# A change to a kernel

A Trainium2 kernel in raw Bass. Each change is traced through the code before it is run; then its result is given, and at the end why.

## The inputs

From the reference program:

~~~python
kernel_name = 'mk_flamingo_gated_d2_seqx_r4_a7a548'
~~~

The reference program's inputs, by name, type and shape:

~~~text
x: float32 [16, 256, 256]
ctx_1024: float32 [16, 256, 256]
g_xattn: float32 [2]
g_ffn: float32 [2]
L0_xattn_igate_w: float32 [8, 768]
L0_xattn_igate_b: float32 [8]
L0_xattn_fgate_w: float32 [8, 768]
L0_xattn_fgate_b: float32 [8]
L0_xattn_ln_scale: float32 [256]
L0_ffn_W_fc: float32 [1024, 256]
L0_ffn_b_fc: float32 [1024]
L0_ffn_A_fc: float32 [16, 256]
L0_ffn_B_fc: float32 [1024, 16]
L0_ffn_W_proj: float32 [256, 1024]
L0_ffn_b_proj: float32 [256]
L0_ffn_A_proj: float32 [16, 1024]
L0_ffn_B_proj: float32 [256, 16]
L1_xattn_Wq: float32 [256, 256]
L1_xattn_Wkv: float32 [256, 512]
L1_xattn_Wc: float32 [256, 256]
L1_ffn_router_w: float32 [256, 8]
L1_ffn_router_b: float32 [8]
L1_ffn_w1: float32 [8, 256, 512]
L1_ffn_b1: float32 [8, 512]
L1_ffn_w2: float32 [8, 512, 256]
L1_ffn_b2: float32 [8, 256]
L1_ffn_sw1: float32 [2, 256, 512]
L1_ffn_sb1: float32 [2, 512]
L1_ffn_sw2: float32 [2, 512, 256]
L1_ffn_sb2: float32 [2, 256]
~~~

## The kernel

This version passes the check below. Parts that the changes do not touch are left out, as marked.

~~~python
from contextlib import ExitStack
import numpy as np
import concourse.bass as bass
from concourse import mybir
from concourse.alu_op_type import AluOpType as ALU
F32 = mybir.dt.float32
F32R = mybir.dt.float32r
BF16 = mybir.dt.bfloat16
ACT = mybir.ActivationFunctionType
AX = mybir.AxisListType
RMAX = bass.bass_isa.ReduceOp.max
P = 128
# ... lines 13 to 21 left out
def after(engine, semaphore, value):
    if not isinstance(value, int) or value > 0:
        engine.wait_ge(semaphore, value)
def alone(engine, semaphore, value, passed):
    if not isinstance(value, int) or value > 0:
        engine.wait_ge(semaphore, value)
        engine.sem_inc(passed, 1)
def cleared_semaphores(nc, ctx, prefix):
# ... lines 30 to 32 left out
    def semaphore(name):
# ... lines 34 to 36 left out
class Chain:
    def __init__(self, engine, semaphore, per, passed=None):
        self.engine, self.semaphore, self.per, self.passed = engine, semaphore, per, passed
    def begin(self, n):
        self.base, self.step = n * self.per, 0
    def __call__(self, instruction):
        self.step += 1
        assert self.step <= self.per
        instruction.then_inc(self.semaphore, 1)
        if self.passed is None:
# ... lines 47 to 66 stand in the diff
    J = S // P
    LO = 32
    HALF = P // 2
class FirstInputs:
    def __init__(self, nc, ctx, sem, ctx_in, ctx_t, ln_scale, ln_s, m_dram):
        S, D, H, J = Mlstm.S, Mlstm.D, Mlstm.H, Mlstm.J
# ... lines 73 to 118 left out
        def sb(name, shape, dt=F32R):
            return ctx.enter_context(nc.sbuf_tensor("b_" + name, shape, dt))
        self.R, self.D, self.FF = rank, 256, w_fc_t.shape[2]
        self.KD, self.KF = self.D // P, self.FF // P
        self.G = 2 * rank
        self.WIDE = self.D + self.G
# ... lines 125 to 163 left out
        last = self.up[2 * G:3 * G, self.up_kept[i]]
# ... lines 165 to 184 left out
    LAST = 2
    def __init__(self, nc, ctx, sem, tok_all, ident, m_dram):
        B, S, H, J = Mlstm.B, Mlstm.S, Mlstm.H, Mlstm.J
        def sb(name, shape):
            return ctx.enter_context(nc.sbuf_tensor("ar_" + name, shape, F32))
# ... lines 190 to 207 left out
        H, S, LO = Mlstm.H, Mlstm.S, Mlstm.LO
        for at, dst, placed in ((0, self.f, f_placed), (LO, self.gate_i, i_placed)):
# ... lines 210 to 234 left out
        step = Chain(dve, self.scan, 2)
# ... lines 236 to 239 left out
        step(dve.scalar_tensor_tensor(out=log_f, in0=f, scalar=0.0, in1=small, op0=ALU.min, op1=ALU.subtract))
# ... lines 241 to 255 left out
        rows, done = ((self.a, self.a_done), (self.thr, self.thr_done))[i]
# ... lines 257 to 272 left out
    B, S, H, J = Mlstm.B, Mlstm.S, Mlstm.H, Mlstm.J
# ... lines 274 to 277 left out
        sem = cleared_semaphores(nc, ctx, "a_")
        first = FirstInputs(nc, ctx, sem, ctx_in, ctx_t, ln_scale, lora.ln_s, m_dram)
        rows = GateRows(nc, ctx, sem, tok_all, ident, m_dram)
# ... lines 281 to 285 left out
    B, S, D, H, J, LO, HALF = Mlstm.B, Mlstm.S, Mlstm.D, Mlstm.H, Mlstm.J, Mlstm.LO, Mlstm.HALF
    T = 2 * J
    TOK = T * P
    STEPS = B // 2
    WARM = 2
    R, G = lora.R, lora.G
    with ExitStack() as ctx:
        def sb(name, shape, dt=F32):
            return ctx.enter_context(nc.sbuf_tensor("ag_" + name, shape, dt))
        def bank(name, shape):
            return ctx.enter_context(nc.psum_tensor("ag_" + name, shape, F32))
        sem = cleared_semaphores(nc, ctx, "ag_")
# ... lines 298 to 321 left out
        padded, up_padded, down_hi_done, down_lo_done = sem("padded"), sem("up_padded"), sem("down_hi_done"), sem("down_lo_done")
# ... lines 323 to 565 left out
    B, S, D, H, DH, J = Mlstm.B, Mlstm.S, Mlstm.D, Mlstm.H, Mlstm.DH, Mlstm.J
    SCALE = float(DH) ** -0.5
    W = S + P
    R = 2
# ... lines 570 to 580 left out
        def sb(name, shape, dt=F32):
            return ctx.enter_context(nc.sbuf_tensor("a_" + name, shape, dt))
# ... lines 583 to 617 left out
        b_zt_done, b_zt_hi_done, b_zt_lo_done = [sem(f"b_{k}") for k in ("zt_done", "zt_hi_done", "zt_lo_done")]
# ... lines 619 to 893 left out
    J, S, D, H = 2, 256, 256, 16
# ... lines 895 to 900 left out
        def sb(name, shape, dt=F32):
            return ctx.enter_context(nc.sbuf_tensor("c_" + name, shape, dt, side="right"))
        J, S, D = self.J, self.S, self.D
        self.ctx_t, self.parts = t["ctx_t"], (t["wq"], t["wk"], t["wv"], t["wc"])
# ... lines 905 to 925 left out
    D, FF, G, WIDE = lora.D, lora.FF, lora.G, lora.WIDE
    T = 4
    TOK = T * P
    CHUNKS = x_all.shape[1] // T
    KD, KF = D // P, FF // P
# ... lines 931 to 933 left out
    LAST = T - 1
    HT = lora.late_hn.shape[1]
    with ExitStack() as ctx:
        def sb(name, shape, dt=F32):
            return ctx.enter_context(nc.sbuf_tensor("b_" + name, shape, dt))
        def bank(name, shape):
            return ctx.enter_context(nc.psum_tensor("b_" + name, shape, F32))
        sem = cleared_semaphores(nc, ctx, "b_")
# ... lines 942 to 958 left out
        z_done, zt_done, zt_hi_done, zt_lo_done = sem("z_done"), sem("zt_done"), sem("zt_hi_done"), sem("zt_lo_done")
        low_done, low_hi_done, low_lo_done = sem("low_done"), sem("low_hi_done"), sem("low_lo_done")
        padded, sums_done, low2_kept = sem("padded"), sem("sums_done"), sem("low2_kept")
# ... lines 962 to 964 left out
        gelu_hi = sem("gelu_hi")
# ... lines 966 to 978 left out
        S = attn.S
# ... lines 980 to 1184 left out
            def before_last(n):
                split_zt(n + 1, range(0, 1))
                dve.wait_ge(x_added, 3 * T)
                for j in range(AT):
                    dve.bn_stats(a_stats[:, j, :], x_all[:, j, :]).then_inc(a_stats_done, 1)
                split_zt(n + 1, range(1, KD))
                for j in range(AT):
                    dve.wait_ge(a_stats_done, j + 1)
                    dve.bn_aggr(a_mv[:, j, :], a_stats[:, j, :]).then_inc(a_mv_done, 1)
                split_low(n + 1)
                low_weight(0, 1)
                keep_low2(n)
                low_weight(1, 0)
                first_norm(range(attn.J))
                gelus(n + 1)
# ... lines 1200 to 1365 left out
            outputs_last(CHUNKS - 1)
class RoutedRows:
# ... lines 1368 to 1378 stand in the diff
        self.banks = [ctx.enter_context(nc.psum_tensor(f"d_bank{i}", [P, 512], F32)) for i in range(self.EARLY)]
        self.zt_hi, self.zt_lo = [[self.tokens(u, part) for u in range(2)] for part in range(2)]
    def tokens(self, u, part):
        return self.e_hi[u][:].rearrange("p (k c t) -> p k c t", k=2, c=self.KD)[:, part]
def phase_attention(nc, x_all, ident, half_neg, attn, routed):
    B, S, D, H = 16, 256, 256, 16
# ... lines 1385 to 1387 left out
    PAIRS = H // 2
    K_MAX = K3 + 2
    OSLOT = 32
    QUAD = P // OSLOT
    QUADS = H // QUAD
    R = 3
# ... lines 1394 to 1399 left out
    with ExitStack() as ctx:
        def sb(name, shape, dt=F32):
            return ctx.enter_context(nc.sbuf_tensor("c_" + name, shape, dt))
        sem = cleared_semaphores(nc, ctx, "c_")
# ... lines 1404 to 1440 left out
        z_done, zt_done, zt_hi_done, zt_lo_done = sem("z_done"), sem("zt_done"), sem("zt_hi_done"), sem("zt_lo_done")
# ... lines 1442 to 1457 left out
        d_stats, d_mv, d_rstd = sb("d_stats", [P, routed.TILES, 6]), sb("d_mv", [P, routed.TILES, 2]), sb("d_rstd", [P, routed.TILES])
# ... lines 1459 to 1463 left out
            def load(n):
                after(sync, ct_lo_done, n - 1)
                sync.dma_start(c_raw[n % CR][:], ctx_t[:, :, n * S:(n + 1) * S]).then_inc(c_loaded[n % CR], 16)
# ... lines 1467 to 1621 left out
        def _(dve):
# ... lines 1623 to 1672 left out
            def routed_stats(some):
# ... lines 1674 to 1676 left out
                for t in some:
                    dve.wait_ge(d_stats_done, t + 1)
                    dve.bn_aggr(d_mv[:, t, :], d_stats[:, t, :]).then_inc(d_mv_done, 1)
# ... lines 1680 to 1686 stand in the diff
                dve.tensor_tensor(routed.zt_lo[r], d_zt_ps[r], routed.zt_hi[r], ALU.subtract).then_inc(d_zt_lo_done, 1)
# ... lines 1688 to 1939 left out
def moe_sizes(x_all, router_w, w2_in):
    class S:
        D, E, NE, FF = 256, router_w.shape[2], w2_in.shape[0], w2_in.shape[2] * P
        TILES = x_all.shape[1]
        T = 2
        TOK = T * P
        CHUNKS = TILES // T
        KD, KF = D // P, FF // P
# ... lines 1948 to 1960 stand in the diff
            return ctx.enter_context(nc.sbuf_tensor("d_" + name, shape, dt))
# ... lines 1962 to 1973 stand in the diff
            w2_hi, w2_lo = sb("w2_hi", [P, S.E, S.KF, S.D], F32R), sb("w2_lo", [P, S.E, S.KF, S.D], F32R)
            s1_hi, s1_lo = routed.w1_hi, routed.w1_lo
# ... lines 1976 to 1978 left out
            banks = routed.banks + [ctx.enter_context(nc.psum_tensor(f"d_bank{i}", [P, 512], F32)) for i in range(routed.EARLY, 8)]
            z_in_loaded = [sem(f"z_in_loaded{u}") for u in range(2)]
            e_loaded = [sem(f"e_loaded{u}") for u in range(2)]
        route = moe_route(nc, S, M, ctx, sem, x_all, tanh_g, ident, half_neg, routed, w1_in, router_b, b1_in, w2_in, z_rows, zt_kept)
        experts = moe_experts(nc, S, M, ctx, sem, route, ident, passed, w1_in, w2_in, b2_in, z_rows, y_rows, zt_kept)
        combine = moe_combine(nc, S, M, sem, route, experts, x_all, tanh_g, zt_kept, y_rows, out)
        block = ctx.enter_context(nc.Block())
        @block.sync
        def _(sync):
            route.sync(sync)
            experts.sync(sync)
            combine.sync(sync)
        @block.gpsimd
# ... lines 1992 to 1998 stand in the diff
            experts.scalar(act)
            combine.scalar(act)
# ... lines 2001 to 2010 left out
def moe_route(nc, S, M, ctx, sem_of, x_all, tanh_g, ident, half_neg, routed, w1_in, router_b, b1_in, w2_in, z_rows, zt_kept):
    E, NE, KD, KF, FF, D, T, TOK, TOP = S.E, S.NE, S.KD, S.KF, S.FF, S.D, S.T, S.TOK, S.TOP
    TILES, CHUNKS = S.TILES, S.CHUNKS
    HR, GR = 3, 4
# ... lines 2015 to 2018 left out
    PT = 2 * T
    GT = 4 * T
# ... lines 2021 to 2025 left out
    def sb(name, shape, dt=F32):
        return ctx.enter_context(nc.sbuf_tensor("dr_" + name, shape, dt))
    def sem(name):
# ... lines 2029 to 2035 stand in the diff
            return routed.tokens(u, part)
        return M.w2_hi[:, TURNED_AT[u], KD * part:KD * part + KD, :]
    def turned_all(engine, u):
        engine.wait_ge(zt_stored[u], 32 * ((CHUNKS - 1 - u) // ZR + 1))
        engine.wait_ge(gates_done, CHUNKS)
# ... lines 2041 to 2050 left out
    mean_var, rstd = [sb(f"mean_var{u}", [P, PT, 2]) for u in range(NR)], [sb(f"rstd{u}", [P, PT]) for u in range(NR)]
    gates, top = sb("gates", [P, GT, E]), sb("top", [P, GT, 8])
    top_i, top_f = sb("top_i", [P, GT, 8], mybir.dt.uint32), sb("top_f", [P, GT, TOP])
# ... lines 2054 to 2073 stand in the diff
        return M.banks[(n * KF + m) % HR] if isinstance(n, int) and n < MID else M.banks[m]
    def y_bank(n, u):
        return M.banks[7 if isinstance(n, int) and n < MID else 6 + u][:].rearrange("p (t d) -> p t d", t=T)
# ... lines 2077 to 2080 left out
    z_done, zt_done, zt_hi_done, zt_lo_done = sem("z_done"), sem("zt_done"), sem("zt_hi_done"), sem("zt_lo_done")
    gates_done, both_done, rank_done, pos_done, pos_kept = sem("gates_done"), sem("both_done"), sem("rank_done"), sem("pos_done"), sem("pos_kept")
    route, ranked = sem("route"), sem("ranked")
    hid_done, gelu_hi, gelu_full, gelu_lo = sem("hid_done"), sem("gelu_hi"), sem("gelu_full"), sem("gelu_lo")
    y_done, x_added = sem("y_done"), sem("x_added")
    scattered = [sem(f"scattered{i}") for i in range(2)]
# ... lines 2087 to 2093 stand in the diff
    ALL_SPLITS = list(SPLITS.values()) + [2, 3]
    def on_sync(sync):
        for dst, src in ((b1[:], b1_in), (rb[:], router_b.partition_broadcast(P))):
            sync.dma_start(dst, src).then_inc(small_loaded, 16)
        sync.dma_start(w2_raw, w2_in[E]).then_inc(shared_loaded, 16)
# ... lines 2099 to 2107 left out
        def load(n):
            sync.wait_ge(zt_stored[n % ZR], 32 * (n // ZR + 1))
            if n >= DIRECT + 2:
# ... lines 2111 to 2117 stand in the diff
                sync.dma_start(z_rows[bass.ds(row, TOK), :].rearrange("(t p) d -> p t d", p=P), zeros[:]).then_inc(padded, 16)
        for r in range(2):
# ... lines 2120 to 2136 left out
        at = [sync.value_load(M.tiles_at[:, 1, u:u + 1], min_val=0, max_val=(E + 1) * S.ROWS - TOK) for u in range(2)]
# ... lines 2138 to 2140 left out
        for u in range(2):
            sync.dma_start(M.z_in[u][:], z_rows[bass.ds(at[u], TOK), :].rearrange("(t p) d -> p t d", p=P)).then_inc(M.z_in_loaded[u], 16)
        for u in range(ZR):
            sync.wait_ge(zt_stored[u], 32 * ((CHUNKS - 1 - u) // ZR + 1))
    def on_gpsimd(pool):
        def rstds(q):
            pool.wait_ge(mv_done, PT * (q + 1))
            pool.tensor_scalar(rstd[q % NR][:], mean_var[q % NR][:, :, 1], LN_EPS, None, ALU.add).then_inc(var_eps, 1)
            pool.wait_ge(var_eps, q + 1)
            pool.tensor_tensor(rstd[q % NR][:], rstd[q % NR][:], half_neg[:, 0:PT], ALU.pow).then_inc(rstd_done, 1)
        def scatter(i):
# ... lines 2152 to 2167 stand in the diff
        pool.iota(expert[:], pattern=[[1, E]], base=0, channel_multiplier=0, allow_small_or_imprecise_dtypes=True)
        pool.iota(M.count[:], pattern=[[S.ROWS, E]], base=0, channel_multiplier=0, allow_small_or_imprecise_dtypes=True)
        pool.iota(base[:], pattern=[[S.ROWS, E + 1]], base=0, channel_multiplier=0, allow_small_or_imprecise_dtypes=True)
        pool.iota(tile_no[:], pattern=[[1, S.PAIR_TILES]], base=0, channel_multiplier=0, allow_small_or_imprecise_dtypes=True)
        pool.wait_ge(pool_ready, 1)
        pool.affine_select(out=above[:, 0, :], in_=above[:, 0, :], compare_op=ALU.is_gt, fill=0.0, base=0,
                           pattern=[[1, P]], channel_multiplier=-1).then_inc(pool_ready, 1)
        rstds(2)
        for h in range(CHUNKS):
            if h == 2:
                scatter(0)
            if PT * (h + 3) < TILES:
                rstds(h + 3)
            if h >= 2 and PT * (h - 2) < TILES:
                for i in range(max(1, PT * (h - 2)), PT * (h - 1)):
                    scatter(i)
    def on_scalar(act, turn_experts):
# ... lines 2185 to 2234 left out
    def on_vector(dve, turn_experts):
# ... lines 2236 to 2253 left out
        def hidden(n, m):
            dve.wait_ge(gelu_hi, n * KF + m + 1)
            dve.wait_ge(gelu_full, n * KF + m + 1)
            dve.tensor_tensor(g_lo[n % 2][:, m, :], g_full[:, m % GR, :], g_hi[n % 2][:, m, :], ALU.subtract).then_inc(gelu_lo, 1)
        def output(n):
# ... lines 2259 to 2265 stand in the diff
            step(dve.tensor_tensor(gates[:], gates_ps[g % 2][:, :, 1, :],
                                   rb[:].rearrange("p (a e) -> p a e", a=1).broadcast_to([P, GT, E]), ALU.add))
            step(dve.tensor_tensor(gates[:], gates_ps[g % 2][:, :, 0, :], gates[:], ALU.add))
            for t in range(GT):
                ins = dve.max(top[:, t, :], gates[:, t, :])
            step(ins)
            for t in range(GT):
                ins = dve.max_index(top_i[:, t, :], top[:, t, :], gates[:, t, :])
# ... lines 2274 to 2279 stand in the diff
                                   top_f[:].rearrange("p t (k a) -> p t k a", a=1).broadcast_to([P, GT, TOP, E]), ALU.is_equal))
            after(dve, rank_done, g - 1)
            dve.tensor_tensor(both[g % 2][:, 0:GT, :], pick[:, :, 0, :], pick[:, :, 1, :], ALU.add).then_inc(both_done, 1)
# ... lines 2283 to 2292 left out
        chain = Chain(dve, last, 48)
        chain.begin(0)
        def count_tiles():
            dve.tensor_copy(pad_i[:, 0:E], M.count[0:1, :]).then_inc(pads_done, 1)
            dve.tensor_copy(pad_i[:, E:E + 1], base[0:1, E:E + 1]).then_inc(pads_done, 1)
# ... lines 2298 to 2300 left out
            chain(dve.tensor_scalar(tiles[:], tiles[:], ROUND, ROUND, ALU.add, ALU.subtract))
            chain(dve.tensor_copy(ends[:, 0:1], zero1[:, 0:1]))
# ... lines 2303 to 2330 stand in the diff
        def split_first(u):
            dve.wait_ge(first_hi, 2 * (u + 1))
# ... lines 2333 to 2337 left out
        for done in (stats_done, mv_done, z_done):
            dve.sem_inc(done, PT)
# ... lines 2340 to 2348 left out
        for h in range(CHUNKS):
# ... lines 2350 to 2378 left out
            if h == 8:
                count_tiles()
# ... lines 2381 to 2387 stand in the diff
                place_tiles(range(E // 2, E))
                write_tables()
        turn_experts(dve)
        output(CHUNKS - 1)
    def on_tensor(pe, turn_experts):
# ... lines 2393 to 2487 left out
        first = MID + 2
        loops = (CHUNKS - 1 - first) // 2
# ... lines 2490 to 2499 left out
    stage = Stage()
    stage.sync, stage.gpsimd, stage.scalar, stage.vector, stage.tensor = on_sync, on_gpsimd, on_scalar, on_vector, on_tensor
    stage.small_loaded, stage.scattered, stage.split_lo, stage.tables_done = small_loaded, scattered, split_lo, tables_done
    stage.gelu_lo, stage.y_done, stage.x_added, stage.exp_done, stage.den, stage.diff = gelu_lo, y_done, x_added, exp_done, den, diff
    return stage
def moe_experts(nc, S, M, ctx, sem_of, route, ident, passed, w1_in, w2_in, b2_in, z_rows, y_rows, zt_kept):
    E, KD, KF, FF, D, T, TOK = S.E, S.KD, S.KF, S.FF, S.D, S.T, S.TOK
    HR, AHEAD = 4, 2
    ORDER = (("load_w", 3), ("begin", 1), ("split_w", 2), ("load", 4), ("turn_in", 2), ("first", 1), ("second", 0))
    def sem(name):
        return sem_of("e_" + name)
    def one(name, shape, dt=F32):
        return ctx.enter_context(nc.sbuf_tensor(f"de_{name}", shape, dt))
    def sb(name, shape, dt=F32):
        return [one(f"{name}{u}", shape, dt) for u in range(2)]
# ... lines 2515 to 2520 stand in the diff
    first_kept = one("first_kept", [P, 2 * KD * TOK], F32R)
# ... lines 2522 to 2527 left out
    z_loaded, w_loaded = [sem(f"z_loaded{u}") for u in range(2)], [sem(f"w_loaded{u}") for u in range(2)]
    stored = [sem(f"stored{u}") for u in range(2)]
    w_hi_done, w_lo_done = sem("w_hi_done"), sem("w_lo_done")
    zt_done, zt_hi_done, zt_lo_done = sem("zt_done"), sem("zt_hi_done"), sem("zt_lo_done")
# ... lines 2532 to 2537 stand in the diff
        return 16 * (i // 2) if isinstance(i, int) else 8 * (i - u)
    def prepared(i):
        return isinstance(i, int) and i < AHEAD
    def turned_before(i):
        return isinstance(i, int) and i == 0
    def turn_act(act, i=0, u=0):
        act.wait_ge(zt_done, i + 1)
# ... lines 2545 to 2549 left out
    def turn_pe(pe, i=0, u=0):
# ... lines 2551 to 2558 left out
        mm.then_inc(zt_done, 1)
    def on_sync(sync):
        def load_w(i, u):
            if prepared(i):
                return
            if isinstance(i, int) and i < 2 * AHEAD:
                sync.wait_ge(route.split_lo, E)
            after(sync, w_lo_done, i - 3)
            e = sync.value_load(M.tiles_at[:, 0, bass.ds(i, 1)], min_val=0, max_val=E - 1)
            sync.dma_start(w_raw[u][:], w1_in[bass.ds(e, 1)].rearrange("e p f -> p (e f)")).then_inc(w_loaded[u], 16)
# ... lines 2569 to 2575 stand in the diff
                    load_kept(n)
            if isinstance(i, int) and i == AHEAD:
                sync.dma_start(s1_raw, w1_in[S.NE - 1, :, 0:KD * FF].rearrange("p (c f) -> p c f", c=KD)).then_inc(last_loaded, 16)
                load_kept(0)
# ... lines 2580 to 2593 stand in the diff
            alone(pool, gelu_lo, KF * (i - 1), passed)
            pool.tensor_copy(bias[u][:], w_raw[u][:, KD * FF:KD * FF + KF]).then_inc(w_hi_done, 1)
# ... lines 2596 to 2609 stand in the diff
            for e in range(E + 1, S.NE):
                pool.tensor_tensor(shared, shared, out_bias[:, e, :], ALU.add).then_inc(bias_shared, 1)
                pool.wait_ge(bias_shared, e - E)
            pool.tensor_scalar(shared, shared, 1.0 / (S.NE - E), None, ALU.mult).then_inc(bias_shared, 1)
            pool.wait_ge(bias_shared, S.NE - E)
            add_bias(range(E // 2))
        def add_bias(some):
# ... lines 2617 to 2623 stand in the diff
                turn_act(act, i, u)
        def gelu(i, u, m):
            act.wait_ge(hid_done, KF * i + m + 1)
            after(act, gelu_lo, KF * (i - 1) + m + 1)
            if m == 0:
                if prepared(i):
                    act.wait_ge(route.gelu_lo, KF * S.CHUNKS)
                    act.wait_ge(route.y_done, S.CHUNKS - 1 + i)
# ... lines 2632 to 2634 left out
        def begin(i, u):
            gelu(i, u, 0)
        def first(i, u):
            for m in range(1, KF):
                gelu(i, u, m)
            if isinstance(i, int) and i == LAST_TILE - 1:
                act.wait_ge(last_loaded, 16)
                act.activation(M.s1_hi[:], s1_raw, ACT.Copy).then_inc(last_hi, 1)
        pipeline(act, S.PAIR_TILES, ORDER, {"begin": begin, "turn_in": turn_in, "first": first})
# ... lines 2644 to 2681 stand in the diff
                turn_pe(pe, i, u)
# ... lines 2683 to 2689 left out
        def begin(i, u):
            pe.wait_ge(zt_lo_done, i + 1)
            if prepared(i):
                pe.wait_ge(route.split_lo, E)
            else:
                pe.wait_ge(w_lo_done, i - 1)
            hidden(i, u, 0)
        def first(i, u):
            for m in range(1, KF):
                hidden(i, u, m)
        def second(i, u):
            e = pe.value_load(M.tiles_at[:, 0, bass.ds(i, 1)], min_val=0, max_val=E - 1)
            if prepared(i):
                pe.wait_ge(route.split_lo, E + 2)
                pe.wait_ge(route.x_added, S.CHUNKS - 1 + i)
            after(pe, y_copied, i - 1)
            pe.wait_ge(gelu_lo, KF * (i + 1))
            for t in range(T):
                cols = slice(t * P, (t + 1) * P)
                for m in range(KF):
                    hi, lo = [w[:, bass.ds(e, 1), m, :].rearrange("p e f -> p (e f)") for w in (M.w2_hi, M.w2_lo)]
                    mm = three_passes(pe, y_ps[u][:, t, :], (g_hi[u][:, m, cols], g_lo[u][:, m, cols]), (hi, lo), m == 0, m == KF - 1)
            mm.then_inc(y_done, 1)
        pipeline(pe, S.PAIR_TILES, ORDER, {"begin": begin, "turn_in": turn_in, "first": first, "second": second})
    stage = Stage()
    stage.sync, stage.gpsimd, stage.scalar, stage.vector, stage.tensor = on_sync, on_gpsimd, on_scalar, on_vector, on_tensor
    stage.turn_act, stage.turn_dve, stage.turn_pe = turn_act, turn_dve, turn_pe
    stage.kept_at, stage.kept_loaded, stage.stored, stage.last_lo = kept_at, kept_loaded, stored, last_lo
    stage.gelu_lo, stage.y_done, stage.y_copied = gelu_lo, y_done, y_copied
    return stage
def moe_combine(nc, S, M, sem_of, route, experts, x_all, tanh_g, zt_kept, y_rows, out):
    E, NE, KD, KF, FF, D, T, TOK, TOP = S.E, S.NE, S.KD, S.KF, S.FF, S.D, S.T, S.TOK, S.TOP
    CHUNKS = S.CHUNKS
    HR, GR = 4, 4
    RR = 4
    HEAD = 3
    LAST = CHUNKS - 1
    def sem(name):
        return sem_of("c_" + name)
# ... lines 2729 to 2731 left out
    rows = [M.w2_lo[:, u].bitcast(F32) for u in range(RR)]
    hid = M.banks[0:HR]
    y = [M.banks[6 + u][:].rearrange("p (t d) -> p t d", t=T) for u in range(2)]
    gathered = [sem(f"gathered{u}") for u in range(RR)]
    x_stored, prob_done = sem("x_stored"), sem("prob_done")
    hid_done, gelu_hi, gelu_full, gelu_lo = sem("hid_done"), sem("gelu_hi"), sem("gelu_full"), sem("gelu_lo")
    y_done, weighed, x_added = sem("y_done"), sem("weighed"), sem("x_added")
# ... lines 2739 to 2744 stand in the diff
            if n >= HEAD + 2:
                sync.wait_ge(hid_done, KF * (n - 1))
            sync.dma_start(kept[n].bitcast(F32), zt_kept[n].rearrange("p k t -> p (k t)")).then_inc(kept_loaded[n % 2], 16)
        def store(n):
            sync.wait_ge(x_added, n + 1)
            sync.dma_start(out_tiles[:, T * n:T * (n + 1), :], x_all[:, T * n:T * (n + 1), :]).then_inc(x_stored, 16)
# ... lines 2751 to 2777 stand in the diff
        for n in range(CHUNKS):
            for m in range(KF):
# ... lines 2780 to 2784 left out
                act.activation(g_hi[n % 2][:, m, :], hid[m % HR][:, 0:TOK], ACT.Gelu, bias=b1[:, NE - 1, m:m + 1]).then_inc(gelu_hi, 1)
    def on_vector(dve):
        chain = Chain(dve, prob_done, 4)
        chain.begin(0)
        def probabilities():
            second = M.prob[:, :, 1:2].rearrange("p t a -> p (t a)")
            first = M.prob[:, :, 0:1].rearrange("p t a -> p (t a)")
            dve.wait_ge(route.exp_done, 1)
# ... lines 2793 to 2796 left out
        def hidden(n):
            for m in range(KF):
                dve.wait_ge(gelu_hi, n * KF + m + 1)
# ... lines 2800 to 2806 stand in the diff
            dve.scalar_tensor_tensor(out=xs, in0=rows[n % RR][:, t * TOP + k, :], scalar=M.prob[:, T * n + t, k:k + 1], in1=xs,
                                     op0=ALU.mult, op1=ALU.add).then_inc(weighed, 1)
# ... lines 2809 to 2812 left out
        def outputs_last(t):
            dve.wait_ge(weighed, T * TOP * CHUNKS)
# ... lines 2815 to 2837 left out
    def on_tensor(pe):
# ... lines 2839 to 2868 left out
        loops = (CHUNKS - HEAD) // 2
# ... lines 2870 to 2874 left out
        for n in range(HEAD + 2 * loops, CHUNKS + 1):
            if n < CHUNKS:
# ... lines 2877 to 2883 stand in the diff
        stored = ctx.enter_context(nc.semaphore("stored"))
# ... lines 2885 to 2887 left out
        def _(sync):
            for c in range(4):
                sync.dma_start(ov[:, 8 * c:8 * c + 8, :], x_all[:, 8 * c:8 * c + 8, :]).then_inc(stored, 16)
            sync.wait_ge(stored, 64)
def flamingo_kernel(nc, t, out, phases="ABCD"):
    with ExitStack() as ctx:
        x_all = ctx.enter_context(nc.sbuf_tensor("x_all", [P, 32, 256], F32))
        tanh_g = ctx.enter_context(nc.sbuf_tensor("tanh_g", [P, 4], F32))
        ident = ctx.enter_context(nc.sbuf_tensor("ident", [P, P], F32))
        half_neg = ctx.enter_context(nc.sbuf_tensor("half_neg", [P, 8], F32))
        passed = ctx.enter_context(nc.semaphore("passed"))
# ... lines 2899 to 2957 left out
~~~

## The check

Each version is built for the chip and then run in the instruction-level simulator with its race detector on. The run must end, and the outputs must be finite and agree with the reference within bounds. A version can fail by a data race, a semaphore race, a deadlock, NaN or inf, wrong values, a read of memory that it has not written, or a refusal by the build. The simulator fills memory that was never written with NaN and refuses most reads of bytes that still belong to an earlier tile.

## Change 1, to the kernel above

~~~diff
--- before.py
+++ after.py
@@ -47,20 +47,20 @@
             self.engine.wait_ge(self.semaphore, self.base + self.step)
         else:
             alone(self.engine, self.semaphore, self.base + self.step, self.passed)
-def pipeline(engine, count, order, parts, head=3):
+def pipeline(engine, count, order, parts, head=3, per=2):
     offsets = [offset for _, offset in order]
-    loops = (count - max(offsets) - head) // 2
+    loops = (count - max(offsets) - head) // per
     def step(n, u):
         for name, offset in order:
             if name in parts and not (isinstance(n, int) and not 0 <= n + offset < count):
-                parts[name](n + offset, (u + offset) % 2)
+                parts[name](n + offset, (u + offset) % per)
     for n in range(-max(offsets), head):
-        step(n, n % 2)
+        step(n, n % per)
     with engine.Fori(0, loops) as i:
-        for k in range(2):
-            step(2 * i + (head + k), (head + k) % 2)
-    for n in range(head + 2 * loops, count - min(offsets)):
-        step(n, n % 2)
+        for k in range(per):
+            step(per * i + (head + k), (head + k) % per)
+    for n in range(head + per * loops, count - min(offsets)):
+        step(n, n % per)
 class Mlstm:
     B, S, D, H = 16, 256, 256, 8
     DH = D // H
@@ -1368,11 +1368,13 @@
     TILES = 4
     EARLY = 3
     E, KD, FF = 8, 2, 512
+    D = 256
+    WIDE = D + 2
     def __init__(self, nc, ctx, router_w, w1_in):
         def sb(name, shape, dt=F32R):
             return ctx.enter_context(nc.sbuf_tensor("d_" + name, shape, dt))
         self.router_w, self.w1_in = router_w, w1_in[self.E, :, 0:self.KD * self.FF].rearrange("p (c f) -> p c f", c=self.KD)
-        self.z = sb("z0", [P, self.TILES, 256], F32)
+        self.z = sb("z0", [P, self.TILES, self.WIDE], F32)
         self.w1_hi, self.w1_lo = sb("sw1_hi", [P, self.KD, self.FF]), sb("sw1_lo", [P, self.KD, self.FF])
         self.rw = sb("rw", [P, self.KD, 2, self.E])
         self.e_hi = [sb(f"e_hi{u}", [P, self.KD * self.FF]) for u in range(2)]
@@ -1680,7 +1682,7 @@
             def routed_norm(some):
                 dve.wait_ge(d_rstd_done, 1)
                 for t in some:
-                    dve.tensor_scalar(routed.z[:, t, :], x_all[:, t, :], d_mv[:, t, 0:1], d_rstd[:, t:t + 1],
+                    dve.tensor_scalar(routed.z[:, t, 0:D], x_all[:, t, :], d_mv[:, t, 0:1], d_rstd[:, t:t + 1],
                                       ALU.subtract, ALU.mult).then_inc(d_z_done, 1)
             def routed_lo(r):
                 dve.wait_ge(d_zt_hi_done, r + 1)
@@ -1948,13 +1950,15 @@
         TOP = 2
         ROWS = (TILES + T) * P
         PAIR_TILES = TOP * TILES // T + E - 1
+        WIDE = RoutedRows.WIDE
+        PAIRS = TOP * TILES * P
     return S
 class Stage:
     pass
 def phase_moe(nc, x_all, tanh_g, ident, half_neg, passed, routed, router_w, router_b, w1_in, b1_in, w2_in, b2_in, out):
     S = moe_sizes(x_all, router_w, w2_in)
-    z_rows = nc.dram_tensor("d_z_rows", [(S.E + 1) * S.ROWS, S.D], F32, kind="Internal").ap()
-    y_rows = nc.dram_tensor("d_y_rows", [S.PAIR_TILES * S.TOK, S.D], F32, kind="Internal").ap()
+    z_rows = nc.dram_tensor("d_z_rows", [(S.E + 1) * S.ROWS, S.WIDE], F32, kind="Internal").ap()
+    y_rows = nc.dram_tensor("d_y_rows", [S.PAIRS + S.TOP * S.TOK, S.D], F32, kind="Internal").ap()
     zt_kept = nc.dram_tensor("d_zt_kept", [S.CHUNKS, P, 2, S.KD * S.TOK], F32, kind="Internal").ap()
     with ExitStack() as ctx:
         def sb(name, shape, dt=F32):
@@ -1962,12 +1966,12 @@
         sem = cleared_semaphores(nc, ctx, "d_")
         class M:
             prob = sb("prob", [P, S.TILES, S.TOP])
-            pos = sb("pos", [P, S.TILES, S.TOP], mybir.dt.int32)
+            tile_expert = sb("tile_expert", [P, S.PAIR_TILES])
             count = sb("count", [P, S.E])
             tiles_at = sb("tiles_at", [1, 2, S.PAIR_TILES], mybir.dt.int32)
             half_tanh = sb("half_tanh", [P, 1])
             b1 = sb("b1", [P, S.NE, S.KF])
-            z_in = [sb(f"z_in{u}", [P, S.T, S.D]) for u in range(2)]
+            z_in = [sb(f"z_in{u}", [P, S.T, S.WIDE]) for u in range(2)]
             e_raw = [sb(f"e_raw{u}", [P, S.KD * S.FF + S.KF]) for u in range(2)]
             e_hi, e_lo = routed.e_hi, [sb(f"e_lo{u}", [P, S.KD * S.FF], F32R) for u in range(2)]
             e_bias = [sb(f"e_bias{u}", [P, S.KF]) for u in range(2)]
@@ -1992,7 +1996,6 @@
         def _(pool):
             route.gpsimd(pool)
             experts.gpsimd(pool)
-            combine.gpsimd(pool)
         @block.scalar
         def _(act):
             route.scalar(act, experts.turn_act)
@@ -2029,7 +2032,12 @@
         return sem_of("r_" + name)
     MID = CHUNKS // 2
     def z_tile(i):
+        return z_row(i)[:, 0:D]
+    def z_row(i):
         return routed.z[:, i, :] if i < routed.TILES else z[:, i - routed.TILES, :]
+    def z_cols(first, count, col):
+        tiles = routed.z[:, first:first + count] if first < routed.TILES else z[:, first - routed.TILES:first - routed.TILES + count]
+        return tiles[:, :, col:col + 1]
     TURNED_AT = (None, None, 4, 5, 6, 7)
     def tokens_at(u, part):
         if u < 2:
@@ -2054,20 +2062,20 @@
     pick = sb("pick", [P, GT, TOP, E])
     both = [sb(f"both{u}", [P, GT + 1, E], BF16) for u in range(2)]
     row, row_k = sb("row", [P, GT, E]), sb("row_k", [P, GT, TOP, E])
-    pos_all, past_region = sb("pos_all", [P, TILES, TOP]), sb("past_region", [P, E, TILES, TOP])
+    pos_all = sb("pos_all", [P, TILES, TOP])
     pos_i = sb("pos_i", [P, TILES * TOP], I32)
     diff, den = sb("diff", [P, TILES]), sb("den", [P, TILES])
     w2_hi, w2_lo, g_full, g_hi, g_lo = M.s2_hi, M.s2_lo, M.g_full, M.g_hi, M.g_lo
-    zeros = sb("zeros", [P, T, D])
+    zeros = sb("zeros", [P, T, S.WIDE])
     tile_no = sb("tile_no", [P, S.PAIR_TILES])
     cnt, tiles, ends = sb("cnt", [P, E]), sb("tiles", [P, E]), sb("ends", [P, E + 1])
     base, base_step = sb("base", [P, E + 1]), sb("base_step", [P, E])
-    past = sb("past", [1, E, S.PAIR_TILES])
-    tab = sb("tab", [1, 2, S.PAIR_TILES])
+    past = sb("past", [P, E, S.PAIR_TILES])
+    tab = sb("tab", [P, 2, S.PAIR_TILES])
     zero1 = sb("zero1", [P, E])
     pad_i = sb("pad_i", [1, E + 1], I32)
-    with nc.sbuf_tensor("dr_z", [P, TILES - routed.TILES, D], F32) as z:
-        w2_raw = z[:, TILES - 2 * PT:TILES - PT, :]
+    with nc.sbuf_tensor("dr_z", [P, TILES - routed.TILES, S.WIDE], F32) as z:
+        w2_raw = z[:, TILES - 2 * PT:TILES - PT, 0:D]
     zt_ps = [M.banks[4 + u][:].rearrange("p (c t) -> p c t", c=KD) for u in range(2)]
     route_ps = [M.banks[i][:].rearrange("p (t e) -> p t e", e=E) for i in (3, 6)]
     def hid_bank(n, m):
@@ -2087,7 +2095,7 @@
     zt_stored, zt_loaded = [sem(f"zt_stored{u}") for u in range(ZR)], [sem(f"zt_loaded{u}") for u in range(2)]
     weights_loaded = [sem(f"weights_loaded{i}") for i in range(len(LOADED))]
     split_hi, first_hi, split_lo, tables_done = sem("split_hi"), sem("first_hi"), sem("split_lo"), sem("tables_done")
-    padded, zeros_set = sem("padded"), sem("zeros_set")
+    padded, zeros_set, tokens_set = sem("padded"), sem("zeros_set"), sem("tokens_set")
     diff_done, exp_done, last, pads_done = sem("diff_done"), sem("exp_done"), sem("last"), sem("pads_done")
     SPLITS = {(8, 1): 6, (8, 3): 7, (9, 1): 4, (9, 3): 5, (10, 1): 0, (10, 3): 1}
     FIRST_TILES = {(14, 1): 0, (14, 3): 1}
@@ -2111,7 +2119,7 @@
                 sync.wait_ge(hid_done, KF * (n - 1))
             sync.dma_start(zt_in[n % 2][:].rearrange("p k c t -> p k (c t)").bitcast(F32), zt_kept[n]).then_inc(zt_loaded[n % 2], 16)
         def clear_rows(some):
-            sync.wait_ge(zeros_set, 1)
+            sync.wait_ge(zeros_set, 3)
             sync.wait_ge(pads_done, 2)
             for e in some:
                 row = sync.value_load(pad_i[:, e:e + 1], min_val=0, max_val=(E + 1) * S.ROWS - TOK)
@@ -2152,16 +2160,23 @@
             group, place = i // GT, i % GT
             if place == 0:
                 pool.wait_ge(pos_done, group + 1)
+                pool.wait_ge(tokens_set, 2)
             apart = 5 * place // 2 if group == GROUPS - 1 else place
             pool.wait_ge(gelu_hi, KF * (2 * group + 3) + apart if i > 0 else 2 * KF)
             for k in range(TOP):
                 at = TOP * i + k
-                pool.indirect_dma_start(z_rows, bass.IndirectOffsetOnAxis(ap=pos_i[:, at:at + 1], axis=0), z_tile(i),
+                pool.indirect_dma_start(z_rows, bass.IndirectOffsetOnAxis(ap=pos_i[:, at:at + 1], axis=0), z_row(i),
                                         None).then_inc(scattered[2 * i // TILES], 16)
         pool.sem_inc(var_eps, 1)
         pool.sem_inc(rstd_done, 1)
         pool.memset(above[:], 1.0).then_inc(pool_ready, 1)
-        pool.memset(zeros[:], 0.0).then_inc(zeros_set, 1)
+        pool.memset(zeros[:, :, 0:D], 0.0).then_inc(zeros_set, 1)
+        pool.memset(zeros[:, :, D + 1:], -1.0).then_inc(zeros_set, 1)
+        pool.iota(zeros[:, :, D:D + 1], pattern=[[2 * P, T], [0, 1]], base=S.PAIRS + 1, channel_multiplier=2,
+                  allow_small_or_imprecise_dtypes=True).then_inc(zeros_set, 1)
+        for first, count in ((0, routed.TILES), (routed.TILES, TILES - routed.TILES)):
+            pool.iota(z_cols(first, count, D), pattern=[[2 * P, count], [0, 1]], base=2 * P * first + 1, channel_multiplier=2,
+                      allow_small_or_imprecise_dtypes=True).then_inc(tokens_set, 1)
         for u in range(2):
             pool.memset(both[u][:], 0.0)
         rstds(1)
@@ -2259,7 +2274,7 @@
             dve.wait_ge(y_done, n + 1)
             xs = x_all[:, T * n:T * (n + 1), :]
             dve.scalar_tensor_tensor(out=xs, in0=y_bank(n, n % 2), scalar=M.half_tanh[:, 0:1], in1=xs, op0=ALU.mult, op1=ALU.add).then_inc(x_added, 1)
-        step, after_pick = Chain(dve, route, 6), Chain(dve, ranked, 4)
+        step, after_pick = Chain(dve, route, 7), Chain(dve, ranked, 4)
         def choose(g):
             step.begin(g)
             dve.wait_ge(gates_done, GT // T * (g + 1))
@@ -2274,6 +2289,10 @@
             step(ins)
         def mark(g):
             step(dve.tensor_copy(top_f[:], top_i[:, :, 0:TOP]))
+            begun = max(0, routed.TILES - GT * g)
+            if begun > 0:
+                dve.tensor_copy(z_cols(GT * g, begun, D + 1), top_i[:, 0:begun, 0:1])
+            step(dve.tensor_copy(z_cols(GT * g + begun, GT - begun, D + 1), top_i[:, begun:, 0:1]))
             dve.tensor_tensor(diff[:, GT * g:GT * (g + 1)], top[:, :, 1:2].rearrange("p t a -> p (t a)"),
                               top[:, :, 0:1].rearrange("p t a -> p (t a)"), ALU.subtract).then_inc(diff_done, 1)
             step(dve.tensor_tensor(pick[:], expert[:].rearrange("p (a b e) -> p a b e", a=1, b=1).broadcast_to([P, GT, TOP, E]),
@@ -2303,28 +2322,25 @@
             chain(dve.tensor_tensor_scan(ends[:, 1:E + 1], tiles[:], zero1[:], 0.0, ALU.add, ALU.add))
         def mark_tiles():
             for e in range(E):
-                ins = dve.tensor_scalar(past[:, e, :], tile_no[0:1, :], ends[0:1, e + 1:e + 2], None, ALU.is_ge)
+                ins = dve.tensor_scalar(past[:, e, :], tile_no[:], ends[:, e + 1:e + 2], None, ALU.is_ge)
             chain(ins)
             chain(dve.scalar_tensor_tensor(out=base[:, 0:E], in0=ends[:, 0:E], scalar=-float(TOK), in1=base[:, 0:E], op0=ALU.mult, op1=ALU.add))
             chain(dve.tensor_tensor(base_step[:], base[:, 1:E + 1], base[:, 0:E], ALU.subtract))
-            dve.tensor_scalar(tab[:, 1, :], tile_no[0:1, :], float(TOK), None, ALU.mult)
-        def past_regions():
-            for e in range(1, E):
-                dve.tensor_scalar(past_region[:, e], pos_all[:], float(e * S.ROWS), base_step[:, e - 1:e], ALU.is_ge, ALU.mult)
+            dve.tensor_scalar(tab[:, 1, :], tile_no[:], float(TOK), None, ALU.mult)
+        def begin_tables():
             chain(dve.tensor_copy(tab[:, 0, :], past[:, 0, :]))
         def place_tiles(some):
             for e in some:
                 if e > 0:
                     dve.tensor_tensor(tab[:, 0, :], tab[:, 0, :], past[:, e, :], ALU.add)
-                    dve.tensor_tensor(pos_all[:], pos_all[:], past_region[:, e], ALU.subtract)
-                chain(dve.scalar_tensor_tensor(out=tab[:, 1, :], in0=past[:, e, :], scalar=base_step[0:1, e:e + 1], in1=tab[:, 1, :],
+                chain(dve.scalar_tensor_tensor(out=tab[:, 1, :], in0=past[:, e, :], scalar=base_step[:, e:e + 1], in1=tab[:, 1, :],
                                                op0=ALU.mult, op1=ALU.add))
         def write_tables():
-            dve.tensor_copy(M.pos[:], pos_all[:])
-            chain(dve.scalar_tensor_tensor(out=past[:, 0, :], in0=tile_no[0:1, :], scalar=-float(TOK), in1=past[:, E - 1, :], op0=ALU.mult, op1=ALU.mult))
+            chain(dve.scalar_tensor_tensor(out=past[:, 0, :], in0=tile_no[:], scalar=-float(TOK), in1=past[:, E - 1, :], op0=ALU.mult, op1=ALU.mult))
             chain(dve.tensor_tensor(tab[:, 1, :], tab[:, 1, :], past[:, 0, :], ALU.add))
             chain(dve.tensor_scalar(tab[:, 0, :], tab[:, 0, :], float(E - 1), None, ALU.min))
-            dve.tensor_copy(M.tiles_at[:], tab[:]).then_inc(tables_done, 1)
+            chain(dve.tensor_copy(M.tile_expert[:], tab[:, 0, :]))
+            dve.tensor_copy(M.tiles_at[:], tab[0:1]).then_inc(tables_done, 1)
         def split(e):
             dve.wait_ge(split_hi, ALL_SPLITS.index(e) + 1)
             dve.tensor_tensor(M.w2_lo[:, e], M.w2_lo[:, e].bitcast(F32), M.w2_hi[:, e], ALU.subtract).then_inc(split_lo, 1)
@@ -2381,7 +2397,7 @@
             if h == 9:
                 mark_tiles()
             if h == 10:
-                past_regions()
+                begin_tables()
             if h == 11:
                 place_tiles(range(0, E // 2))
             if h == 12:
@@ -2515,6 +2531,8 @@
     z, w_raw, w_hi, w_lo, bias = M.z_in, M.e_raw, M.e_hi, M.e_lo, M.e_bias
     zt_hi, zt_lo = sb("zt_hi", [P, KD, TOK], F32R), sb("zt_lo", [P, KD, TOK], F32R)
     ys = sb("ys", [P, T, D])
+    OR = 4
+    chosen, to_row = one("chosen", [P, T]), [one(f"to_row{r}", [P, T], mybir.dt.int32) for r in range(OR)]
     out_bias = one("out_bias", [P, S.NE, D])
     last_raw = one("last_raw", [P, KD * FF])
     s1_raw, s2_raw = last_raw[:].rearrange("p (c f) -> p c f", c=KD), last_raw[:].rearrange("p (m d) -> p m d", m=KF)
@@ -2532,6 +2550,7 @@
     bias_loaded, bias_shared = sem("bias_loaded"), sem("bias_shared")
     hid_done, gelu_full, gelu_hi, gelu_lo = sem("hid_done"), sem("gelu_full"), sem("gelu_hi"), sem("gelu_lo")
     y_done, y_copied = sem("y_done"), sem("y_copied")
+    chosen_done, rows_known = sem("chosen_done"), sem("rows_known")
     last_loaded, last_hi, last_lo = sem("last_loaded"), sem("last_hi"), sem("last_lo")
     kept_loaded = [sem(f"kept_loaded{u}") for u in range(2)]
     def before_last(i, u):
@@ -2569,7 +2588,14 @@
         def load_kept(n):
             after(sync, kept_loaded[n % 2], 16 * (n // 2))
             sync.dma_start(kept_at[n].bitcast(F32), zt_kept[n].rearrange("p k t -> p (k t)")).then_inc(kept_loaded[n % 2], 16)
-        def store(i, u):
+        def load(i, u):
+            if prepared(i):
+                return
+            sync.wait_ge(zt_done, i - 1)
+            sync.wait_ge(rows_known, i - 1)
+            row = sync.value_load(M.tiles_at[:, 1, bass.ds(i, 1)], min_val=0, max_val=(E + 1) * S.ROWS - TOK)
+            sync.dma_start(z[u][:], z_rows[bass.ds(row, TOK), :].rearrange("(t p) d -> p t d", p=P)).then_inc(z_loaded[u], 16)
+        def load_late(i, u):
             if isinstance(i, int) and i == LAST_TILE - 1:
                 sync.wait_ge(hid_done, KF * LAST_TILE)
                 for n in (1, 2):
@@ -2580,14 +2606,13 @@
             if isinstance(i, int) and i == LAST_TILE - 2:
                 sync.wait_ge(last_lo, 1)
                 sync.dma_start(s2_raw, w2_in[S.NE - 1]).then_inc(last_loaded, 16)
-            sync.wait_ge(y_copied, i + 1)
-            sync.dma_start(y_rows[bass.ds(i * TOK, TOK), :].rearrange("(t p) d -> p t d", p=P), ys[u][:]).then_inc(stored[u], 16)
         for u in range(2):
             sync.wait_ge(M.z_in_loaded[u], 16)
         sync.dma_start(out_bias[:], b2_in.rearrange("e d -> (e d)").partition_broadcast(P).rearrange("p (e d) -> p e d", e=S.NE)).then_inc(bias_loaded, 16)
-        pipeline(sync, S.PAIR_TILES, ORDER, {"load_w": load_w, "second": store})
+        pipeline(sync, S.PAIR_TILES, ORDER, {"load_w": load_w, "load": load, "second": load_late})
     def on_gpsimd(pool):
-        def split_w(i, u):
+        def split_w(i, r):
+            u = r % 2
             if prepared(i):
                 return
             alone(pool, w_loaded[u], before_last(i, u), passed)
@@ -2596,14 +2621,12 @@
             pool.tensor_copy(w_hi[u][:], w_raw[u][:, 0:KD * FF]).then_inc(w_hi_done, 1)
             if isinstance(i, int) and i == AHEAD:
                 add_bias(range(E // 2, E))
-        def load(i, u):
-            if prepared(i):
-                return
-            alone(pool, zt_done, i - 1, passed)
-            row = pool.value_load(M.tiles_at[:, 1, bass.ds(i, 1)], min_val=0, max_val=(E + 1) * S.ROWS - TOK)
-            pool.dma_start(z[u][:], z_rows[bass.ds(row, TOK), :].rearrange("(t p) d -> p t d", p=P)).then_inc(z_loaded[u], 16)
-            if isinstance(i, int) and i == AHEAD:
-                share_bias()
+        def scatter(i, r):
+            alone(pool, rows_known, i + 1, passed)
+            alone(pool, y_copied, i + 1, passed)
+            for t in range(T):
+                pool.indirect_dma_start(y_rows, bass.IndirectOffsetOnAxis(ap=to_row[r][:, t:t + 1], axis=0), ys[r % 2][:, t, :],
+                                        None).then_inc(stored[r % 2], 16)
         def share_bias():
             shared = out_bias[:, E, :]
             pool.wait_ge(bias_loaded, 16)
@@ -2617,7 +2640,8 @@
             shared = out_bias[:, E, :]
             for e in some:
                 pool.tensor_tensor(out_bias[:, e, :], out_bias[:, e, :], shared, ALU.add).then_inc(bias_shared, 1)
-        pipeline(pool, S.PAIR_TILES, ORDER, {"split_w": split_w, "load": load})
+        share_bias()
+        pipeline(pool, S.PAIR_TILES, (("split_w", 2), ("scatter", -1)), {"split_w": split_w, "scatter": scatter}, per=OR)
     def on_scalar(act):
         def turn_in(i, u):
             if not turned_before(i):
@@ -2644,38 +2668,50 @@
         act.wait_ge(last_loaded, 32)
         act.activation(M.s2_hi[:], s2_raw, ACT.Copy).then_inc(last_hi, 1)
     def on_vector(dve):
-        def split_w(i, u):
+        def split_w(i, r):
+            u = r % 2
             if prepared(i):
                 return
             dve.wait_ge(w_hi_done, 2 * (i - 1))
             dve.tensor_tensor(w_lo[u][:], w_raw[u][:, 0:KD * FF], w_hi[u][:], ALU.subtract).then_inc(w_lo_done, 1)
-        def turn_in(i, u):
+        def turn_in(i, r):
+            u = r % 2
             if not turned_before(i):
                 turn_dve(dve, i, u)
+            if prepared(i):
+                dve.wait_ge(M.z_in_loaded[u], 16)
+            else:
+                dve.wait_ge(z_loaded[u], before_last(i, u))
+            after(dve, rows_known, i)
+            dve.tensor_tensor(chosen[:], z[u][:, :, D + 1], M.tile_expert[:, bass.ds(i, 1)].broadcast_to([P, T]), ALU.is_equal).then_inc(chosen_done, 1)
+            dve.wait_ge(chosen_done, i + 1)
+            after(dve, stored[u], 2 * before_last(i, u) - 16 * T)
+            dve.tensor_tensor(to_row[r][:], z[u][:, :, D], chosen[:], ALU.subtract).then_inc(rows_known, 1)
         def low_part(i, u, m):
             dve.wait_ge(gelu_hi, KF * i + m + 1)
             dve.wait_ge(gelu_full, KF * i + m + 1)
             dve.tensor_tensor(g_lo[u][:, m, :], g_full[:, m, :], g_hi[u][:, m, :], ALU.subtract).then_inc(gelu_lo, 1)
-        def begin(i, u):
-            low_part(i, u, 0)
-        def first(i, u):
+        def begin(i, r):
+            low_part(i, r % 2, 0)
+        def first(i, r):
             for m in range(1, KF):
-                low_part(i, u, m)
+                low_part(i, r % 2, m)
         def split_last(k, low, raw, high):
             dve.wait_ge(last_hi, k + 1)
             dve.tensor_tensor(low[:], raw, high[:], ALU.subtract).then_inc(last_lo, 1)
-        def second(i, u):
+        def second(i, r):
+            u = r % 2
             if isinstance(i, int) and i == LAST_TILE - 2:
                 split_last(0, M.s1_lo, s1_raw, M.s1_hi)
             dve.wait_ge(y_done, i + 1)
-            after(dve, stored[u], before_last(i, u))
+            after(dve, stored[u], T * before_last(i, u))
             if isinstance(i, int) and i == 0:
                 dve.wait_ge(bias_shared, S.NE)
             e = dve.value_load(M.tiles_at[:, 0, bass.ds(i, 1)], min_val=0, max_val=E - 1)
             dve.tensor_tensor(ys[u][:], y_ps[u], out_bias[:, bass.ds(e, 1), :].broadcast_to([P, T, D]), ALU.add).then_inc(y_copied, 1)
             if isinstance(i, int) and i == LAST_TILE - 1:
                 split_last(1, M.s2_lo, s2_raw, M.s2_hi)
-        pipeline(dve, S.PAIR_TILES, ORDER, {"begin": begin, "split_w": split_w, "turn_in": turn_in, "first": first, "second": second})
+        pipeline(dve, S.PAIR_TILES, ORDER, {"begin": begin, "split_w": split_w, "turn_in": turn_in, "first": first, "second": second}, per=OR)
     def on_tensor(pe):
         def turn_in(i, u):
             if not turned_before(i):
@@ -2739,6 +2775,7 @@
     last_done, last_added = sem("last_done"), sem("last_added")
     y_last = [y[LAST % 2][:, 0, :]] + [hid[t][:, 0:D] for t in range(1, T)]
     out_tiles = out.rearrange("b (j p) d -> p (b j) d", p=P)
+    pairs = y_rows[0:S.PAIRS, :].rearrange("(t p k) d -> p t k d", p=P, k=TOP)
     def on_sync(sync):
         def load(n):
             sync.wait_ge(kept_loaded[n % 2], 16 * (n // 2))
@@ -2751,27 +2788,26 @@
         def store_last(t):
             sync.wait_ge(last_added, t + 1)
             sync.dma_start(out_tiles[:, T * LAST + t, :], x_all[:, T * LAST + t, :]).then_inc(x_stored, 16)
+        def load_rows(n):
+            after(sync, weighed, T * TOP * (n - RR + 1))
+            sync.dma_start(rows[n % RR].rearrange("p (t k) d -> p t k d", t=T), pairs[:, T * n:T * (n + 1)]).then_inc(gathered[n % RR], 16)
         sync.wait_ge(experts.y_done, S.PAIR_TILES)
         for n in range(HEAD, HEAD + 2):
             load(n)
+        for u in range(2):
+            sync.wait_ge(experts.stored[u], 16 * T * ((S.PAIR_TILES + 1 - u) // 2))
+        for n in range(2):
+            load_rows(n)
         for n in range(CHUNKS):
             if n + 2 >= HEAD + 2 and n + 2 < CHUNKS:
                 load(n + 2)
+            if n + 2 < CHUNKS:
+                load_rows(n + 2)
             if n >= 1:
                 store(n - 1)
         for t in range(T):
             store_last(t)
         sync.wait_ge(x_stored, 16 * (CHUNKS - 1 + T))
-    def on_gpsimd(pool):
-        for u in range(2):
-            pool.wait_ge(experts.stored[u], 16 * ((S.PAIR_TILES + 1 - u) // 2))
-        for n in range(CHUNKS):
-            after(pool, weighed, T * TOP * (n - RR + 1))
-            for t in range(T):
-                after(pool, gelu_hi, KF * n + (KF // T) * (t if n < LAST else 0) - 1)
-                for k in range(TOP):
-                    pool.indirect_dma_start(rows[n % RR][:, t * TOP + k, :], None, y_rows,
-                                            bass.IndirectOffsetOnAxis(ap=M.pos[:, T * n + t, k:k + 1], axis=0)).then_inc(gathered[n % RR], 16)
     def on_scalar(act):
         act.wait_ge(experts.gelu_lo, KF * S.PAIR_TILES)
         act.wait_ge(experts.y_done, S.PAIR_TILES)
@@ -2800,7 +2836,7 @@
                 dve.wait_ge(gelu_full, n * KF + m + 1)
                 dve.tensor_tensor(g_lo[n % 2][:, m, :], g_full[:, m % GR, :], g_hi[n % 2][:, m, :], ALU.subtract).then_inc(gelu_lo, 1)
         def weigh_one(n, k, t):
-            dve.wait_ge(gathered[n % RR], 16 * T * TOP * (n // RR + 1))
+            dve.wait_ge(gathered[n % RR], 16 * (n // RR + 1))
             if k > 0:
                 dve.wait_ge(weighed, T * (TOP * n + k))
             xs = x_all[:, T * n + t, :]
@@ -2877,7 +2913,7 @@
                 hidden(n, n % 2, kept[n])
             outputs(n - 1, (n - 1) % 2)
     stage = Stage()
-    stage.sync, stage.gpsimd, stage.scalar, stage.vector, stage.tensor = on_sync, on_gpsimd, on_scalar, on_vector, on_tensor
+    stage.sync, stage.scalar, stage.vector, stage.tensor = on_sync, on_scalar, on_vector, on_tensor
     return stage
 def phase_store(nc, x_all, out):
     with ExitStack() as ctx:
~~~

### Trace

1. Hunks in order.
- `pipeline` gains `per`.
- `RoutedRows` gains `WIDE` = 258 and a wider `z0`. `routed_norm` writes columns 0:D.
- `z_rows` becomes 258 wide. `y_rows` becomes PAIRS + 512 rows.
- `M.pos` is dropped, `tile_expert` is added, `z_in` is wider, and `combine.gpsimd` is dropped.
- `z_row` and `z_cols` are new. `past_region` is dropped. `zeros`, `past`, `tab` and `dr_z` are reshaped.
- `tokens_set` is new, and `zeros_set` is awaited at 3.
- The route scatter sends whole rows. Iotas fill the token columns. `mark` writes column D+1, so the `route` chain has 7 steps.
- The table code runs on all partitions.
- Experts: `chosen` and `to_row` (4 slots) are new, tile loads move to sync, and Pool scatters `ys` into `y_rows`. The `stored` counts change.
- Combine: `load_rows` uses plain DMAs, and `gathered` counts 16 per chunk.

2. `pipeline` trips. PAIR_TILES = 2*32/2+7 = 39.
- Vector, per 4: loops = (39-4-3)//4 = 8, so n = 3..34, then 35..38.
- The per-2 engines: 16 loops, also n = 3..34.
- Pool, offsets 2 and -1: loops = (39-2-3)//4 = 8, n = 3..34, then 35..39. `scatter` runs for tiles 0..38, the last at n = 39. At n = 0 its argument is -1 and is skipped.
- Slot `(u + offset) % per` equals tile % 4, and `r % 2` equals tile % 2. `LAST_TILE` tests at 36 and 37 fall on Python integers.

3. Does every column sent by the route scatter have a writer?
- Column D: `pool.iota(z_cols(first, count, D)...)` gives 2*(128*tile+p)+1 over tiles 0..3 and 4..31. `pool.wait_ge(tokens_set, 2)` covers both.
- Column D+1: for g = 0, begun = 4. `z_cols(0,4)` goes to `routed.z` and `z_cols(4,4)` to `z[:,0:4]`. For g = 1, begun = 0 and `z[:,4:12]` is written; g = 3 ends at `z[:,20:28]`.
- The first copy has no increment. The next step's increment on the same in-order Vector queue follows it, before `pos_done`. Written before sent.
- `w2_raw` keeps 0:D of tiles 28..31, bytes disjoint from the iota's columns.

4. Padding rows. `clear_rows` waits `zeros_set` 3, and three increments exist: two memsets and one iota. Row q carries PAIRS+1+2q and expert -1. The maximum q is 255, so the row is PAIRS+511, inside PAIRS+512. Real pairs go to 2*token for the first choice (`chosen` = 1) and 2*token+1 otherwise. This matches `"(t p k) d -> p t k d"`. All integers are below 2^24, hence exact in fp32.

5. Tables. `past` and `tab` now use 128 partitions. Their sources `tile_no`, `ends`, `base` and `base_step` are all [P, ...] and written there. `tab[:,1]` is written without an increment in `mark_tiles`; `begin_tables` ends in a chained wait before `place_tiles` reads it. `tile_expert` is chained after the min, so tiles past the end hold 7, and -1 never equals 7. They read region E, whose rows come from the padding template.

6. `to_row` reuse. `turn_in(i)` waits 32*(i//2)-32 on `stored[u]`. For i = 4 that is 32: tile 0's two DMAs. For i = 5, u = 1: 32, tile 1. For i = 38: 576 = 18 tiles, 0..34 even. Can tile i-2's increments fill that count? Vector performs `turn_in(i)` at step i-2 before `second(i-2)`, so `scatter(i-2)`, which waits `y_copied`, is not yet issued. Exact count, so no ambiguity.

7. `ys` reuse. `second(i)` waits `T * before_last`: for i = 2, 32, tile 0's two DMAs; for i = 37, 576 = tiles 1..35 odd. In combine, u = 0 waits 32*20 and u = 1 waits 32*19, all 39 tiles.

8. `z` reuse after the move to sync. `load(i)` waits `zt_done` i-1 and `rows_known` i-1, thus both the PE's and Vector's reads of tile i-2. Vector waits `z_loaded[u]` at 16*(i//2); i = 2 gives 16. `chosen` is guarded by `rows_known` i and `chosen_done` i+1.

9. Is there a cycle among Pool, Vector and sync?
- Pool step n does `split_w(n+2)`, needing `gelu_lo` for tile n, done in Vector step n-1. Then `scatter(n-1)` needs `y_copied` n, also step n-1.
- Vector step n needs `w_hi_done` for n+2 and `stored` for n-2, which Pool gave at step n-1.
- Vector `second(0)` needs `bias_shared` NE. `share_bias()` runs first, and the rest comes in `split_w(2)` at Pool step 0.
- Sync `load(n+4)` needs tile n+2, handled in step n. It then moves on without `y_copied`. No cycle.

10. Removing the store waits lets sync reach `load_kept(0)` sooner. At step 2 it is preceded by `load(6)`, waiting `zt_done` 5. The PE gives this only after `second(1)`, so the route's `x_added` is complete. The slots behind `kept_at` are left out, but `hid_done` KF*38 still guards chunks 1 and 2.

11. Combine. `load_rows(n)` waits `weighed` 4*(n-3): n = 4 waits 4, chunk 0's four products; n = 15 waits 48. `rows` overlays `w2_lo`, and sync first waits `experts.y_done` 39. `w2_lo[:, u]` is [P,4,256], matching "(t k) d". `gathered` at 16*(n//4+1) has one DMA per chunk per slot, serialised by `weighed`. Rows for n+1 are requested before chunk n's store.

12. Do two scatters touch the same DRAM rows? Real pair rows are unique. Dummy rows are shared: tiles past the end all write PAIRS+1+2q, and padded expert tiles write a part of them. `scatter(i+1)` waits `y_copied` i+2, which implies only `stored` up to tile i-1, so tile i may be in flight. The Trainium skill's DMA page says one queue does not order completion. These rows are never read: `pairs` stops at S.PAIRS. Both DMAs come from the Pool queue with register-free but data-held indices. Whether the detector resolves such indices, or orders one queue's DMAs, is not shown by printed lines. Within one DMA the indices are distinct, so no duplicate-index fault.

13. Space. `past_region` (2048 bytes) and `pos` (256) go; about 256 in the z tensors, 156 for `tile_expert`, 32 in `z_in`, 16 in `zeros` and about 40 for the new tables come. Net smaller. `chosen` and `to_row` may lie over `dr_z`. Their first write follows `M.z_in_loaded`, and that load must follow the scatters that read `dr_z`; the lines for this are left out.

14. Weighing. Values, counts and progress agree everywhere traced. The one open place is the write-after-write on unread dummy rows by adjacent Pool scatters; if it is reported, B comes first. The riskiest new access otherwise is the reuse of `to_row[r]`, closed by `after(dve, stored[u], 2 * before_last(i, u) - 16 * T)`. The forecast is a pass, with B the main alternative.

Verdict before the run: it passes the check (chance of passing: 60 in 100).

### Result

The version failed with a data race.

~~~text
RaceCondition: Single-core race (core 0)
WRITE(d_y_rows) without proper synchronization with prior op WRITE(d_y_rows) that updates d_e_stored0 to 32, but this WRITE only waited on d_e_stored0 >= 0 since its last clear or decrement (17 increments before that are not counted). Both are SDMA packets (numbered per (queue, engine) ring, over the whole run, in the order their producers registered them): prior is packet #65 on SWDGE queue 0 (qPoolDynamic) engine 10; current is packet #67 on SWDGE queue 0 (qPoolDynamic) engine 7: different SDMA engines of one queue, and nothing but a waited semaphore orders packets across engines. Remedy: wa [cut]
Prior Instruction I-11851 :  PL DMACopy out=[dt.float32@d_y_rows_set:[[256, 8704], [1, 256]]] in=[dt.float32@de_ys0_set+256:[[512, 128], [1, 256]], dt.int32@de_to_row0_set+1:[[2, 128], [1, 1]], R[Pool_last_index_11849]] queue=qPoolDynamic mode=Copy oob_is_err=True cce_op=AluOpType.bypass single_packet=False ant_dge_precooked=False  update:S[d_e_stored0]+=16
Current Instruction I-11867 :  PL DMACopy out=[dt.float32@d_y_rows_set:[[256, 8704], [1, 256]]] in=[dt.float32@de_ys1_set+256:[[512, 128], [1, 256]], dt.int32@de_to_row1_set+1:[[2, 128], [1, 1]], R[Pool_last_index_11865]] queue=qPoolDynamic mode=Copy oob_is_err=True cce_op=AluOpType.bypass single_packet=False ant_dge_precooked=False  update:S[d_e_stored1]+=16
~~~

## Trying a fix

Step 12 found this fault. Prior, `ys0` with `to_row0+1`, is tile 0's second scatter, raising `d_e_stored0` to 32; current, `ys1` with `to_row1+1`, is tile 1's. `scatter(i)` needs a wait for tile i-1: `stored[(r + 1) % 2]` at `8 * T * (i + r % 2)`.

~~~diff
--- before.py
+++ after.py
@@ -2625,4 +2625,5 @@
             alone(pool, rows_known, i + 1, passed)
             alone(pool, y_copied, i + 1, passed)
+            alone(pool, stored[(r + 1) % 2], 8 * T * (i + r % 2), passed)
             for t in range(T):
                 pool.indirect_dma_start(y_rows, bass.IndirectOffsetOnAxis(ap=to_row[r][:, t:t + 1], axis=0), ys[r % 2][:, t, :],
~~~

Tile 1 waits for 32 on `stored[0]`, tile 2 for 32 on `stored[1]`, tile 38 for 608. Older tiles are already covered through `y_copied`. Later increments of the awaited semaphore come from Pool after the wait, so they cannot race it, and the wait depends only on DMAs already issued, so no cycle arises. Faults in code not yet reached, such as the earlier `load_kept`, may still show; a pass is somewhat likelier. Chance of passing: 66 in 100.

The patched version passed the check.

The run confirms that ordering adjacent tiles' scatters is enough for the check; the patched version was not run on a chip. The wait cures the race, but adds more order than needed: it also holds back scatters whose rows are all real pairs and already distinct. It gives up the overlap of one tile's scatter with the next, and Pool's later `split_w` stands behind it too.

## Why change 1 failed

The deciding rule comes from the message and from the Trainium skill's DMA page: being on one queue does not order writes across DMA engines, and here no waited semaphore does. The message prints no row. Real pair rows are distinct, so the shared bytes must be dummy rows, which `base=S.PAIRS + 1` numbers alike for every padding block. Before the change, the store wrote `y_rows[bass.ds(i * TOK, TOK), :]`, a block of its own for each tile, so adjacent stores needed no order.

On a chip the race exists, but `pairs` reads only `y_rows[0:S.PAIRS, :]`, so no output would be harmed (not run).

The trace in hindsight. Step 12 had the missing order and the shared rows, and then left open whether the detector resolves indices or orders one queue. The check as stated fails any data race and makes no exception for bytes nobody reads. `base=S.PAIRS + 1` with no tile term, beside waits that omit the previous tile, was enough to forecast the data race. Step 14 let the lack of a reader weigh as if it were an ordering, and ranked the pass first.

A small slip stands in step 9: Pool gives `w_hi_done` for tile n+2 in its step n, by `split_w(n+2)`, and not at step n-1; only `stored` for n-2 comes from step n-1. That `split_w` stands before the scatter and needs only `gelu_lo` from Vector's step n-1, so there is still no cycle. The recounted waits in steps 6 and 7 (32, 576) and the row bound PAIRS+511 in step 4 hold.

To carry over. When scatters from several buffers send padding to common dummy rows, treat those rows as written memory: either each scatter in flight has its own rows, or it is ordered after the earlier one's completion, for instance by a wait on that one's semaphore, its own or through another engine's, even if nothing reads them.
